# A change to a kernel

A Trainium2 kernel in raw Bass. Each change is traced through the code before it is run; then its result is given, and at the end why.

## The inputs

From the reference program:

~~~python
kernel_name = 'mk_decoder_postln_d1_seqx_r2_2adac8'
~~~

The reference program's inputs, by name, type and shape:

~~~text
x: float32 [16, 224, 512]
ctx_1024: float32 [16, 750, 512]
L0_attn_ln_gamma: float32 [512]
L0_attn_ln_beta: float32 [512]
L0_attn_w_qkv: float32 [512, 3072]
L0_attn_w_out: float32 [1024, 512]
L0_attn_log_temp: float32 [1]
L0_xattn_Wq: float32 [512, 512]
L0_xattn_bq: float32 [512]
L0_xattn_Wk: float32 [512, 512]
L0_xattn_bk: float32 [512]
L0_xattn_Wv: float32 [512, 512]
L0_xattn_bv: float32 [512]
L0_xattn_We: float32 [512, 512]
L0_xattn_be: float32 [512]
L0_ffn_ln1_weight: float32 [512]
L0_ffn_ln1_bias: float32 [512]
L0_ffn_ln2_weight: float32 [512]
L0_ffn_ln2_bias: float32 [512]
L0_ffn_qkv_weight: float32 [768, 512]
L0_ffn_proj_weight: float32 [512, 512]
L0_ffn_router_weight: float32 [512, 8]
L0_ffn_moe_w1: float32 [8, 512, 1024]
L0_ffn_moe_w2: float32 [8, 1024, 512]
~~~

## The kernel

This version passes the check below. Parts that the changes do not touch are left out, as marked.

~~~python
import math
from contextlib import ExitStack, contextmanager
import concourse.bass as bass
from concourse import mybir
F32 = mybir.dt.float32
BF16 = mybir.dt.bfloat16
I32 = mybir.dt.int32
U32 = mybir.dt.uint32
I16 = mybir.dt.int16
U8 = mybir.dt.uint8
ALU = mybir.AluOpType
ACT = mybir.ActivationFunctionType
AX = mybir.AxisListType
# ... lines 14 to 17 left out
P = 128
NB, NS, D = 16, 224, 512
T = NB * NS
TT = T // P
KC = D // P
H1, DH1 = 16, 64
IN1 = H1 * DH1
# ... lines 25 to 29 left out
BT = 3
ROW = D + 8
EPS = 1e-5
LG = 4
# ... lines 34 to 44 left out
            def _(pool):
                for s in self.used:
                    pool.sem_clear(s)
# ... lines 48 to 53 left out
            def _(pool):
                for s in self.used:
                    pool.sem_clear(s)
# ... lines 57 to 60 left out
    def link(self, ins):
        ins.then_inc(self.sem, 1)
        self.n += 1
        self.eng.wait_ge(self.sem, self.base + self.n)
# ... lines 65 to 72 left out
def decoder_kernel(nc, a, out):
    V, S, G, PE = nc.vector, nc.scalar, nc.gpsimd, nc.tensor
    ctx = ExitStack()
    phase = Phases(nc)
    with ctx:
# ... lines 78 to 83 left out
        def sb(name, shape, dt=F32, st=ctx, side="low"):
# ... lines 85 to 109 left out
        x_d = a["x"].rearrange("b n d -> (b n) d")
# ... lines 111 to 113 left out
        x1_d = scratch("x_after_attn", (T, D))
# ... lines 115 to 117 left out
        E, FF = 8, 1024
# ... lines 119 to 124 left out
        part = own("part_max", [P, 64])
# ... lines 126 to 128 left out
        psum = ps("psum", [P, 8, D])
        names = {}
        def col(name):
            i = names.setdefault(name, len(names))
            return sc[:, i:i + 1]
        with phase("const", "zero", "id", "ch") as (block, (zero, idn, ch)):
            @block.gpsimd
            def _(pool):
                G.memset(ident[:, :], 0.0).then_inc(zero, 1)
                G.memset(ones[:, :], 1.0)
                pool.wait_ge(zero, 1)
                G.affine_select(out=ident[:, :], in_=ident[:, :], compare_op=ALU.not_equal, fill=1.0, base=0,
                                pattern=[[-1, P]], channel_multiplier=1).then_inc(idn, 1)
            @block.vector
            def _(dve):
                dve.wait_ge(idn, 1)
                V.tensor_copy(identb[:, :], ident[:, :])
                V.memset(sc[:, :], 0.0).then_inc(ch, 1)
                V.memset(part[:, :], 0.0)
                dve.wait_ge(ch, 1)
                V.memset(col("eps"), EPS)
        def scale_of(name, partials):
            with phase("sc" + name, "red", "all", "ch") as (block, (red_done, all_done, chs)):
                @block.vector
                def _(dve):
                    V.tensor_reduce(red[:, 0:1], partials, axis=AX.X, op=ALU.max).then_inc(red_done, 1)
                    dve.wait_ge(all_done, 1)
                    pot_scale(nc, Chain(dve, chs), red[:, 1:2], col("s_" + name), col("i_" + name), t8)
                @block.gpsimd
                def _(pool):
                    pool.wait_ge(red_done, 1)
                    G.partition_all_reduce(red[:, 1:2], red[:, 0:1], P, RMAX).then_inc(all_done, 1)
        def absolute_scale(name, partials, unit):
            with phase("ab" + name, "red", "all", "ch") as (block, (red_done, all_done, chs)):
                @block.vector
                def _(dve):
                    V.tensor_reduce(red[:, 0:1], partials, axis=AX.X, op=ALU.max).then_inc(red_done, 1)
                    dve.wait_ge(all_done, 1)
                    ch = Chain(dve, chs)
                    ch.link(V.tensor_scalar(red[:, 1:2], red[:, 1:2], col(unit), None, ALU.mult))
                    pot_scale(nc, ch, red[:, 1:2], col("s_" + name), col("i_" + name), t8)
# ... lines 170 to 175 stand in the diff
                    G.partition_all_reduce(red[:, 1:2], red[:, 0:1], P, RMAX).then_inc(all_done, 1)
        def products(name, factors):
            with phase("pr" + name, "ch") as (block, (chs,)):
                @block.vector
                def _(dve):
                    ch = Chain(dve, chs)
                    ch.link(V.tensor_copy(col(name), factors[0]))
                    for f in factors[1:]:
                        ch.link(V.tensor_scalar(col(name), col(name), f, None, ALU.mult))
        def statistics(eng, rows, stat, sts, chs, var_done, std_done):
            dve = eng
            with dve.Fori(0, TT // LG) as i:
                ch = Chain(dve, sts, i * 3)
                for q in range(LG):
                    done = V.bn_stats(parts[:, q, :], rows[:, bass.ts(i * LG + q, 1), :].rearrange("p a d -> p (a d)"))
# ... lines 191 to 195 left out
                ch.link(V.tensor_copy(stat[:, bass.ts(i, LG), 6:8], moments[:, :, :]))
            inverse_deviations(dve, stat, chs, var_done, std_done)
        def inverse_deviations(dve, stat, chs, var_done, std_done):
            V.tensor_copy(stat[:, :, 0], stat[:, :, 7]).then_inc(var_done, 1)
            dve.wait_ge(std_done, 1)
            ch = Chain(dve, chs)
            ch.link(V.reciprocal(stat[:, :, 2], stat[:, :, 1]))
            ch.link(V.tensor_tensor(stat[:, :, 3], stat[:, :, 2], stat[:, :, 2], ALU.mult))
            ch.link(V.tensor_scalar(stat[:, :, 4], stat[:, :, 7], col("eps"), -0.5, ALU.add, ALU.mult))
            ch.link(V.tensor_tensor(stat[:, :, 3], stat[:, :, 3], stat[:, :, 4], ALU.mult))
            ch.link(V.tensor_scalar(stat[:, :, 3], stat[:, :, 3], 1.5, None, ALU.add))
            ch.link(V.tensor_tensor(stat[:, :, 2], stat[:, :, 2], stat[:, :, 3], ALU.mult))
        def deviations(act, stat, var_done, std_done):
            act.wait_ge(var_done, 1)
            S.activation(stat[:, :, 1], stat[:, :, 0], ACT.Sqrt, bias=col("eps"), scale=1.0).then_inc(std_done, 1)
# ... lines 211 to 213 left out
                def _(dve):
                    statistics(dve, rows, stat, sts, chs, var_done, std_done)
                @block.scalar
                def _(act):
                    deviations(act, stat, var_done, std_done)
        def normalised(prefix, rows, stat, then=None, measured=False):
            per = 1 if then is None else 1 + then.steps
            with phase(prefix, "st", "ch", "var", "std") as (block, (sts, chs, var_done, std_done)):
                @block.vector
                def _(dve):
                    if not measured:
                        statistics(dve, rows, stat, sts, chs, var_done, std_done)
                    with dve.Fori(0, TT // LG) as i:
                        ch = Chain(dve, chs, i * per + (0 if measured else 6))
                        tiles = [rows[:, bass.ts(i * LG + q, 1), :].rearrange("p a d -> p (a d)") for q in range(LG)]
# ... lines 229 to 236 left out
                def _(act):
                    if not measured:
                        deviations(act, stat, var_done, std_done)
        L1 = ExitStack()
        open_arena("arena_1", SBUF, L1)
        outw_q = sb("w_out_ints", [P, IN1 // P, D], BF16, L1)
        L1a = ExitStack()
        qkvw_q = sb("w_qkv_ints", [P, KC, 3 * IN1], BF16, L1a)
        NCH1 = TT // LG
        IO = IN1 // P
# ... lines 247 to 257 left out
        LX = ExitStack()
        X = sb("x_rows", [P, TT, D], F32, LX, "high")
        stat = sb("ln_stat", [P, TT, 8], F32, LX, "high")
        with ExitStack() as st:
# ... lines 262 to 266 left out
            lv = sb("weight_levels", [P, 2, IO * D], I16, st)
            pieces = sb("ln_parts_of_rows", [P, TT, 6], F32, st)
            maxima = sb("maxima_by_partition", [P, 2, 8], F32, st)
            steps = sb("scale_steps_of_two", [P, 4, 2], F32, st)
            with phase("s1", "g", "o", "r1", "r2", "r3", "a1", "a2", "a3", "var", "std", "rdy", "nrm", "wl", "wc", "ch",
                       *[f"x{i}" for i in range(NCH1)], *[f"w{k}" for k in range(KC)]) as (block, (
                    g_in, o_in, gb_red, w_red, h_red, gb_all, w_all, h_all, var_done, std_done, scale_ready, normed, w_levelled, w_cast, chs, *ins)):
                x_in, w_in = ins[:NCH1], ins[NCH1:]
                def chunk(i):
                    return slice(i * LG, (i + 1) * LG)
                @block.sync
                def _(sp):
                    sp.dma_start(gb[:, 0, :], a["L0_attn_ln_gamma"].partition_broadcast(P)).then_inc(g_in, 16)
                    sp.dma_start(gb[:, 1, :], a["L0_attn_ln_beta"].partition_broadcast(P)).then_inc(g_in, 16)
                    sp.dma_start(col("temp_log"), a["L0_attn_log_temp"].partition_broadcast(P)).then_inc(g_in, 16)
                    for i in range(NCH1):
                        sp.dma_start(X[:, chunk(i), :], x_d.rearrange("(t p) d -> p t d", p=P)[:, chunk(i), :]).then_inc(x_in[i], 16)
                    for k in range(KC):
                        sp.dma_start(qkvw[:, k, :], a["L0_attn_w_qkv"].rearrange("(k p) n -> p k n", p=P)[:, k, :]).then_inc(w_in[k], 16)
                    sp.dma_start(outw[:, :].rearrange("p (k n) -> p k n", k=IO), a["L0_attn_w_out"].rearrange("(k p) n -> p k n", p=P)).then_inc(o_in, 16)
                @block.gpsimd
                def _(pool):
                    pool.wait_ge(gb_red, 1)
                    G.partition_all_reduce(maxima[:, 1, 0:2], maxima[:, 0, 0:2], P, RMAX).then_inc(gb_all, 1)
                    pool.wait_ge(w_red, 1)
                    G.partition_all_reduce(maxima[:, 1, 2:4], maxima[:, 0, 2:4], P, RMAX).then_inc(w_all, 1)
                    pool.wait_ge(h_red, 1)
                    G.partition_all_reduce(maxima[:, 1, 4:5], maxima[:, 0, 4:5], P, RMAX).then_inc(h_all, 1)
                @block.scalar
                def _(act):
                    act.wait_ge(var_done, 1)
                    S.activation(stat[:, :, 1], stat[:, :, 7], ACT.Sqrt, bias=col("eps"), scale=1.0).then_inc(std_done, 1)
                    act.wait_ge(scale_ready, 1)
                    for i in range(NCH1):
                        for t in range(i * LG, (i + 1) * LG):
                            done = S.activation(X[:, t, :], X[:, t, :], ACT.Identity, bias=stat[:, t, 5:6], scale=stat[:, t, 2:3])
                        done.then_inc(normed, 1)
                    for k in range(KC):
                        act.wait_ge(w_levelled, k + 1)
                        S.copy(qkvw_q[:, k, :], lv[:, k % 2, 0:3 * IN1]).then_inc(w_cast, 1)
                    act.wait_ge(w_levelled, KC + 1)
                    S.copy(outw_q[:, :, :].rearrange("p k n -> p (k n)"), lv[:, KC % 2, :]).then_inc(w_cast, 1)
                @block.vector
                def _(dve):
# ... lines 311 to 315 left out
                    for i in range(NCH1):
                        dve.wait_ge(x_in[i], 16)
# ... lines 318 to 323 left out
                    dve.sem_inc(var_done, 1)
# ... lines 325 to 332 left out
                    dve.wait_ge(std_done, 1)
# ... lines 334 to 338 left out
                    V.scalar_tensor_tensor(stat[:, :, 5], stat[:, :, 6], -1.0, stat[:, :, 2], ALU.mult, ALU.mult).then_inc(scale_ready, 1)
                    def scaled(i):
                        dve.wait_ge(normed, i + 1)
# ... lines 342 to 351 left out
                    V.tensor_reduce(maxima[:, 0, 2:3], part[:, 0:KC], axis=AX.X, op=ALU.max).then_inc(w_red, 1)
# ... lines 353 to 355 left out
                    for k in range(2):
                        V.tensor_scalar(lv[:, k, 0:3 * IN1], qkvw[:, k, :], col("i_wqkv"), None, ALU.mult).then_inc(w_levelled, 1)
                    for i in range(KC + 1, NCH1):
                        scaled(i)
                    V.tensor_reduce(maxima[:, 0, 4:5], part[:, 8:8 + NCH1], axis=AX.X, op=ALU.max).then_inc(h_red, 1)
                    for k in range(2, KC):
                        dve.wait_ge(w_cast, k - 1)
                        V.tensor_scalar(lv[:, k % 2, 0:3 * IN1], qkvw[:, k, :], col("i_wqkv"), None, ALU.mult).then_inc(w_levelled, 1)
# ... lines 364 to 383 left out
                    V.tensor_scalar(lv[:, KC % 2, :], outw[:, :], col("i_wout"), None, ALU.mult).then_inc(w_levelled, 1)
# ... lines 385 to 388 left out
        OCS = 3
        SETS = NOC // OCS
        with ExitStack() as st:
            lv = sb("h_levels", [P, 2, D], I16, st)
            hb = sb("h_ints", [P, 2, D], BF16, st)
            zeros = sb("zeros", [P, ROW], F32, st)
            with phase("hq", "z", "zd", "hl", "hb", "tr", "tm", "mm", "mt") as (block, (
                    zero, zeroed, levelled, h_ready, tr_ready, hT_ready, mm_done, max_taken)):
                @block.gpsimd
                def _(pool):
                    G.memset(zeros[:, :], 0.0).then_inc(zero, 1)
                @block.sync
                def _(sp):
                    sp.wait_ge(zero, 1)
                    sp.dma_start(xs_d.rearrange("(p a) d -> p a d", p=P), zeros[:, :].unsqueeze(1).broadcast_to([P, SLOTS // P, ROW])).then_inc(zeroed, 16)
                    sp.dma_start(base_d[T:T + BT * P, :].rearrange("(t p) d -> p t d", p=P),
                                 zeros[:, 0:D].unsqueeze(1).broadcast_to([P, BT, D])).then_inc(zeroed, 16)
                    sp.wait_ge(zeroed, 32)
# ... lines 407 to 409 left out
                def _(dve):
                    def rows_of(n):
                        if n >= 2:
                            dve.wait_ge(h_ready, n - 1)
                        V.tensor_scalar(lv[:, n % 2, :], X[:, n, :], col("i_h"), FLOOR, ALU.mult, ALU.add).then_inc(levelled, 1)
                    def set_of(j, i):
                        m = j * SETS + i
                        dve.wait_ge(mm_done, m + 1)
                        at = 2 + OCS * (m % 2)
                        V.tensor_reduce(part[:, m:m + 1], psum[:, at:at + OCS, :], axis=AX.XY, op=ALU.max, apply_absolute_value=True).then_inc(max_taken, 1)
# ... lines 420 to 427 left out
                def _(act):
                    def ints(n):
                        act.wait_ge(levelled, n + 1)
                        if n >= 2:
                            act.wait_ge(tr_ready, n - 1)
                        S.copy(hb[:, n % 2, :], lv[:, n % 2, :]).then_inc(h_ready, 1)
                    def moved(n):
                        act.wait_ge(tr_ready, n + 1)
                        S.copy(hT[:, :, n * P:(n + 1) * P], psum[:, n % 2, :].bitcast(BF16)[:, 0:D].rearrange("p (k n) -> p k n", k=KC)).then_inc(hT_ready, 1)
# ... lines 437 to 443 left out
                def _(pe):
                    def rows_of(n):
# ... lines 446 to 448 left out
                        for k in range(KC):
                            last = PE.transpose(psum[:, n % 2, :].bitcast(BF16)[:, k * P:(k + 1) * P], hb[:, n % 2, k * P:(k + 1) * P], identb[:, :])
                        last.then_inc(tr_ready, 1)
                    def set_of(j, i):
# ... lines 453 to 455 left out
                        if m >= 2:
                            pe.wait_ge(max_taken, m - 1)
                        for c in range(OCS):
                            oc = i * OCS + c
                            for k in range(KC):
                                last = PE.matmul(psum[:, 2 + OCS * (m % 2) + c, :], qkvw_q[:, k, oc * P:(oc + 1) * P], hT[:, k, j * D:(j + 1) * D],
                                                 start=(k == 0), stop=(k == KC - 1))
                        last.then_inc(mm_done, 1)
# ... lines 464 to 470 left out
        LX.close()
        products("raw", [col("s_h"), col("s_wqkv")])
        absolute_scale("qkv", part[:, 0:NBLK * SETS], "raw")
        QK = ExitStack()
        qk = sb("qk_ints_T", [P, 2 * IN1 // P, T], BF16, QK, "high")
        with ExitStack() as st:
            NPAIR = H1 // 2
            PIECES = ((0, 2), (2, 4), (4, 6), (6, NBLK))
            UN = 2 * len(PIECES)
            lv = sb("qk_levels", [P, 2, 2, D], I16, st)
            dmx = sb("dots_max_by_pair_and_batch", [P, NPAIR * NB], F32, st)
# ... lines 482 to 496 stand in the diff
                    def products_of(m):
                        oc, (lo, hi) = piece(m)
                        if m >= 2:
                            pe.wait_ge(lv_ready, m - 1)
                        for k in range(KC):
                            for j in range(lo, hi):
                                last = PE.matmul(psum[:, 2 * (m % 2) + j - lo, :], qkvw_q[:, k, oc * P:(oc + 1) * P], hT[:, k, j * D:(j + 1) * D],
                                                 start=(k == 0), stop=(k == KC - 1))
                        last.then_inc(mm_done, 1)
                    def dots_of(p, b):
                        d = p * NB + b
                        if b == 0:
                            pe.wait_ge(moved, p * UN + UN)
                        if d >= 2:
                            pe.wait_ge(max_taken, d - 1)
                        for half in range(2):
                            for j in range(2):
                                at = slice(DH1 * j, DH1 * (j + 1))
                                rows = slice(b * NS + half * HALF, b * NS + (half + 1) * HALF)
# ... lines 516 to 531 stand in the diff
                        at = 4 + 2 * (d % 2)
                        V.tensor_reduce(dmx[0:HALF, d:d + 1], psum[0:HALF, at:at + 2, 0:2 * NS], axis=AX.XY, op=ALU.max,
# ... lines 534 to 546 stand in the diff
            vb = sb("v_ints", [HALF, 2, IN1], BF16, st)
            with phase("vq", "mm", "lv", "vr", "lf", "s0", "s1") as (block, (mm_done, lv_ready, v_ready, lv_free, st0, st1)):
                stored = (st0, st1)
                @block.tensor
                def _(pe):
                    with pe.Fori(0, 2 * NB // 2) as pair:
                        i = pair * 2
                        for u in range(2):
                            pe.wait_ge(lv_ready, i + u + 1)
                            for j in range(2):
                                for k in range(KC):
                                    last = PE.matmul(psum[0:HALF, 2 * u + j, :], hT[:, k, bass.ts(i + u, HALF)],
                                                     qkvw_q[:, k, 2 * IN1 + j * D:2 * IN1 + (j + 1) * D],
                                                     start=(k == 0), stop=(k == KC - 1))
                            last.then_inc(mm_done, 1)
                @block.vector
                def _(dve):
                    dve.sem_inc(lv_ready, 2)
                    with dve.Fori(0, 2 * NB // 2) as pair:
                        i = pair * 2
                        for u in range(2):
                            dve.wait_ge(mm_done, i + u + 1)
                            dve.wait_ge(lv_free, i + u + 1)
                            V.tensor_scalar(vlv[:, u, :], psum[0:HALF, 2 * u:2 * u + 2, :].rearrange("p a n -> p (a n)"),
                                            col("off_qkv")[0:HALF], col("c_qkv")[0:HALF], ALU.add, ALU.mult).then_inc(lv_ready, 1)
                @block.scalar
                def _(act):
                    act.sem_inc(lv_free, 2)
                    for s in stored:
                        act.sem_inc(s, 16)
                    with act.Fori(0, 2 * NB // 2) as pair:
                        i = pair * 2
                        for u in range(2):
                            act.wait_ge(lv_ready, i + u + 3)
                            act.wait_ge(stored[u], i * 8 + 16)
                            S.copy(vb[:, u, :], vlv[:, u, :]).then_inc(lv_free, 1)
                @block.sync
                def _(sp):
                    with sp.Fori(0, 2 * NB // 2) as pair:
                        i = pair * 2
                        for u in range(2):
                            sp.wait_ge(lv_free, i + u + 3)
                            sp.dma_start(v_d[bass.ds(i + u, 1)].rearrange("a p n -> p (a n)"), vb[:, u, :]).then_inc(stored[u], 16)
                    for s in stored:
                        sp.wait_ge(s, 16 * (NB + 1))
# ... lines 592 to 608 left out
            def _(dve):
                ch = Chain(dve, chs)
                ch.link(V.tensor_scalar(col("minus_s_d"), col("s_d"), -1.0, None, ALU.mult))
                ch.link(V.tensor_scalar(col("minus_c_d"), col("c_d"), -1.0, None, ALU.mult))
                ch.link(V.tensor_scalar(col("below"), col("c_d"), -0.5, 0.5, ALU.mult, ALU.add))
        with ExitStack() as st:
# ... lines 615 to 620 left out
            with phase("dq", "g0", "g1", "us", "mm", "rr", "rl", "tp", "lv", "ex", "rs", "s0", "s1") as (block, (
# ... lines 622 to 627 left out
                def _(pe):
                    pe.sem_inc(used, 2)
                    with pe.Fori(0, NB // 2) as pair:
                        i = pair * 2
                        for u in range(2):
                            pe.wait_ge(staged[u], stage_count(i, u))
                            for pr in range(NP):
                                pe.wait_ge(lv_ready, (i + u) * NP + pr + 1)
# ... lines 636 to 641 left out
                                last.then_inc(mm_done, 1)
                            pe.wait_ge(mm_done, (i + u) * NP + NP)
                            pe.sem_inc(used, 1)
                @block.vector
                def _(dve):
                    def largest(b, pr):
                        n = b * NP + pr
                        dve.wait_ge(mm_done, n + 1)
                        V.tensor_reduce(rmf[:, pr % 2, :], pair_psum(pr).rearrange("p h (a n) -> p h a n", a=2), axis=AX.X, op=ALU.max).then_inc(max_found, 1)
                    def below_largest(b, u, pr):
# ... lines 652 to 656 left out
                        V.scalar_tensor_tensor(
# ... lines 658 to 660 left out
                            ALU.mult, ALU.add).then_inc(lv_ready, 1)
# ... lines 662 to 668 left out
                    dve.sem_inc(lv_ready, DB)
# ... lines 670 to 672 left out
                def _(pool):
                    for n in range(NB * NP):
                        pool.wait_ge(max_found, n + 1)
                        G.tensor_scalar(rm16[:, n % 2, :], rmf[:, n % 2, :], col("off_d")[0:HALF], col("c_d")[0:HALF],
                                        ALU.add, ALU.mult).then_inc(max_levelled, 1)
                        pool.wait_ge(max_levelled, n + 1)
                        if n >= 2:
                            pool.wait_ge(lv_ready, n - 1 + DB)
                        G.tensor_scalar(top_g[:, n % 2, :], rm16[:, n % 2, :], col("below")[0:HALF], 1.0, ALU.add, ALU.mult).then_inc(top_ready, 1)
                @block.scalar
                def _(act):
                    act.sem_inc(exp_done, 2 * NP)
                    with act.Fori(0, NB // 2) as pair:
                        i = pair * 2
                        for u in range(2):
                            for pr in range(NP):
                                n = (i + u) * NP + pr
                                act.wait_ge(lv_ready, n + 1 + DB)
                                act.wait_ge(exp_done, n + (2 * NP - 1))
                                for j in range(4):
                                    h = 2 * pr + j // 2
                                    last = S.activation(junk[:, pr % 2, j, :], d8[:, u, h, (j % 2) * NS:(j % 2 + 1) * NS], ACT.Exp,
                                                        scale=col("minus_s_d")[0:HALF],
# ... lines 696 to 698 left out
                            S.copy(rsum[:, bass.ts(i + u, 1), :].rearrange("p a n -> p (a n)"), rs_g[:, u, :]).then_inc(sum_kept, 1)
                @block.sync
                def _(sp):
                    def stage_in(b, u):
                        sp.wait_ge(used, b + 1)
                        fence(sp)
                        sp.dma_start(stage[:, u, :, :], qk[:, :, bass.ts(b, NS)]).then_inc(staged[u], 16)
                    def store(b, u):
                        sp.wait_ge(lv_ready, b * NP + (NP + DB))
# ... lines 708 to 726 left out
            def _(dve):
                ch = Chain(dve, chs)
                ch.link(V.reciprocal(ra[:, :, :], rsum[:, :, :]))
                ch.link(V.memset(part[:, :], 0.0))
                ch.link(V.tensor_reduce(part[0:HALF, 0:1], ra[:, :, :], axis=AX.XY, op=ALU.max))
# ... lines 732 to 734 left out
            def _(dve):
                V.tensor_scalar(ra[:, :, :], ra[:, :, :], col("i_a")[0:HALF], None, ALU.mult)
                V.memset(col("minus_aoff"), -AOFF)
        OT = ExitStack()
        oT = sb("out_ints_T", [P, IN1 // P, T], F32, OT, "high")
        with ExitStack() as st:
# ... lines 741 to 751 left out
            with phase("av", "l0", "l1", "sm", "ex", "ab", "tr", "at", "pv", "kp") as (block, (
# ... lines 753 to 757 left out
                def _(sp):
                    with sp.Fori(0, NB // 2) as pair:
                        for u in range(2):
                            b = pair * 2 + u
                            sp.wait_ge(exp_done, b * NP + NP)
                            sp.wait_ge(pv_done, b * NP + NP)
                            fence(sp)
                            sp.dma_start(d8[:, u, :, :].rearrange("p h n -> p (h n)"),
                                         d_d[bass.ds(b, 1)].rearrange("a p n -> p (a n)")).then_inc(loaded[u], 16)
                            sp.dma_start(vb[:, u, :, :], v_d[bass.ds(b * 2, 2)].rearrange("a p n -> p a n")).then_inc(loaded[u], 16)
                @block.scalar
                def _(act):
                    def keep(b, pr):
                        n = b * NP + pr
                        act.wait_ge(pv_done, n + 1 + 2 * NP)
                        S.copy(oT[:, pr, bass.ts(b, NS)], psum[:, 4 + pr % 4, 0:NS]).then_inc(kept, 1)
                    def body(b, u, first):
                        act.wait_ge(loaded[u], load_count(b, u))
                        for pr in range(NP):
                            n = b * NP + pr
                            act.wait_ge(a_ready, n + 1)
                            S.activation(e[:, pr % 2, :, :], d8[:, u, 2 * pr:2 * pr + 2, :], ACT.Exp,
                                         scale=col("minus_s_d")[0:HALF]).then_inc(exp_done, 1)
# ... lines 781 to 815 left out
                def _(pe):
                    def values(b, u, pr):
# ... lines 818 to 820 left out
                        for j in range(2):
                            h = 2 * pr + j
                            for mt in range(2):
                                last = PE.matmul(psum[DH1 * j:DH1 * j + DH1, 4 + pr % 4, 0:NS], vb[:, u, mt, h * DH1:(h + 1) * DH1],
                                                 aT[:, pr % 2, j, mt * NS:(mt + 1) * NS], start=(mt == 0), stop=(mt == 1))
                        last.then_inc(pv_done, 1)
                    def body(b, u, first):
                        pe.wait_ge(loaded[u], load_count(b, u))
                        for pr in range(NP):
# ... lines 830 to 833 left out
                            for j in range(2):
                                for mt in range(2):
                                    for half in range(2):
                                        at = j * 2 * NS + mt * NS + half * HALF
                                        last = PE.transpose(psum[0:HALF, pr % 2, :].bitcast(BF16)[:, at:at + HALF],
                                                            ab[:, pr % 2, j, half * NS + mt * HALF:half * NS + (mt + 1) * HALF],
                                                            identb[0:HALF, 0:HALF])
                            last.then_inc(tr_ready, 1)
                            if not (first and pr < 1):
                                values(b if pr >= 1 else b - 1, u if pr >= 1 else 1 - u, (pr - 1) % NP)
                    pe.sem_inc(pv_done, 2 * NP)
                    loop1(pe, body)
                    values(NB - 1, (NB - 1) % 2, NP - 1)
        with phase("om", "ch") as (block, (chs,)):
            @block.vector
            def _(dve):
                for k in range(IN1 // P):
# ... lines 851 to 860 stand in the diff
                        dve.wait_ge(mm_done, c + 1)
                        V.tensor_reduce(part[:, c:c + 1], psum[:, c % 2 * LG:(c % 2 + 1) * LG, :], axis=AX.XY, op=ALU.max,
                                        apply_absolute_value=True).then_inc(max_taken, 1)
                    for c in range(NCH1):
                        rows = slice(c * LG * P, (c + 1) * LG * P)
                        if c >= 1:
                            dve.wait_ge(oq_ready, c)
                        V.tensor_scalar(lv[:, :, :], oT[:, :, rows], col("off_o"), col("c_o"), ALU.add, ALU.mult).then_inc(levelled, 1)
                        dve.wait_ge(levelled, c + 1)
                        V.tensor_copy(oq[:, :, rows], lv[:, :, :]).then_inc(oq_ready, 1)
                        if c >= 1:
                            largest(c - 1)
                    largest(NCH1 - 1)
                @block.tensor
                def _(pe):
                    for c in range(NCH1):
# ... lines 877 to 919 stand in the diff
                    def scales(i):
                        at = stat[:, chunk(i), :]
                        dve.wait_ge(std_done, i + 1)
                        ch.link(V.reciprocal(at[:, :, 2], at[:, :, 1]))
                        ch.link(V.tensor_tensor(at[:, :, 3], at[:, :, 2], at[:, :, 2], ALU.mult))
                        ch.link(V.tensor_tensor(at[:, :, 3], at[:, :, 3], at[:, :, 4], ALU.mult))
# ... lines 926 to 944 stand in the diff
                        if i >= 1:
                            scales(i - 1)
                    dve.wait_ge(var_done, NCH1)
# ... lines 948 to 964 stand in the diff
        GH = P // DH2
        NG2 = H2 // GH
        NK = NCTX + 2
        HC = NK // 2
        TP = MT // 2
        r2_d = scratch("xattn_rows", (T, D))
        Wh = {n: own(f"W{n}_high", [P, KC, D], F32R, L2) for n in "qkv"}
        Wl = {n: own(f"W{n}_rest", [P, KC, D], F32R, L2) for n in "qkv"}
        ctxT_h, ctxT_l = (own("ctx_T_" + n, [P, KC, NK], F32R, L2) for n in ("high", "rest"))
        x1T_h, x1T_l = (own("x1_T_" + n, [P, KC, NS], F32R, L2) for n in ("high", "rest"))
# ... lines 975 to 978 left out
        bias = sb("bias_qk_by_partition", [P, 2, NG2], F32, L2)
# ... lines 980 to 994 left out
        def rows_of_x1(b):
            return x1_d[bass.ts(b, NS), :].rearrange("(t p) d -> p t d", p=HALF)
        with ExitStack() as st:
            W = {n: sb(f"W{n}", [P, KC, D], F32, st) for n in "qkv"}
            with phase("w2", "w", "h", "z", "be", "bf", "r") as (block, (w_in, high, zeroed, be_mm, be_read, rows_in)):
                @block.sync
                def _(sp):
# ... lines 1002 to 1004 left out
                    for j, n in enumerate("qk"):
                        sp.dma_start(bias[:, j, :], a["L0_xattn_b" + n].rearrange("(g p) -> p g", p=P), allow_slow_non_contiguous=True).then_inc(w_in, 16)
# ... lines 1007 to 1014 left out
                def _(act):
                    act.wait_ge(w_in, 16 * 8)
                    for n in "qkv":
                        S.copy(Wh[n][:, :, :], W[n][:, :, :]).then_inc(high, 1)
                @block.tensor
                def _(pe):
                    pe.wait_ge(w_in, 16 * 8)
                    for k in range(KC):
                        last = PE.matmul(psum[0:HALF, 0, :], bvT[:, k:k + 1].broadcast_to([P, HALF]), We[:, k, :], start=(k == 0), stop=(k == KC - 1))
                    last.then_inc(be_mm, 1)
                @block.vector
                def _(dve):
                    V.memset(nmx[:, :, :, :], 0.0)
                    V.memset(onesb[:, :], 1.0)
                    dve.wait_ge(be_mm, 1)
                    V.tensor_tensor(be[:, :], psum[0:HALF, 0, :], be[:, :], ALU.add)
                    for i, n in enumerate("qkv"):
                        dve.wait_ge(high, i + 1)
                        V.tensor_tensor(Wl[n][:, :, :], W[n][:, :, :], Wh[n][:, :, :].bitcast(F32), ALU.subtract)
# ... lines 1034 to 1087 left out
        with phase("x2", "c", "x", "y0", "y1", "yb", "cmm", "chi", "clo", "qmm", "qhi", "qmv", "kmm", "khi", "kmv", "vmm", "vmv", "rmm", "rfr", "nmx", "tmm", "tmv",
# ... lines 1089 to 1116 left out
            def _(sp):
                def load_rows(b):
# ... lines 1119 to 1121 left out
                    sp.dma_start(x1_r[:, :, :], rows_of_x1(b)).then_inc(x_in, 16)
# ... lines 1123 to 1168 left out
            def _(pe):
# ... lines 1170 to 1175 left out
                def unit(kind, i, at, b, u):
# ... lines 1177 to 1182 left out
                    elif kind == C:
                        if i == 0:
                            pe.wait_ge(ctx_in, b * 16 + 16)
                        if i == MT:
                            pe.wait_ge(x_in, b * 16 + 16)
# ... lines 1188 to 1342 left out
            def _(act):
                def unit(kind, i, at, b, u):
                    if kind == M:
                        act.wait_ge(t_mm, b * NG2 + (i + 1))
                        S.copy(mxT[:, :], psum[:, at, :].bitcast(BF16)[:, 0:NS]).then_inc(t_moved, 1)
# ... lines 1348 to 1352 left out
                    elif kind == Q:
                        act.wait_ge(q_mm, b * NG2 + (i + 1))
                        S.activation(qT_h[:, i, :], psum[:, at, 0:NS], ACT.Identity, bias=bias[:, 0, i:i + 1], scale=1.0).then_inc(q_high, 1)
                    elif kind == K:
                        act.wait_ge(k_mm, b * (2 * NG2) + (i + 1))
                        S.activation(k_place(kT_h, i), psum[:, at, 0:HC], ACT.Identity, bias=bias[:, 1, i // 2:i // 2 + 1], scale=1.0).then_inc(k_high, 1)
                    elif kind == VV:
                        act.wait_ge(v_mm, b * NV2 + (i + 1))
                        S.copy(vR[:, u, i // 2, i % 2 * DV2:(i % 2 + 1) * DV2], psum[0:MC, at, 0:DV2]).then_inc(v_moved, 1)
                def body(b, u, first, last):
                    for g in range(NG2):
# ... lines 1364 to 1370 left out
                        for t in range(TP):
# ... lines 1372 to 1374 left out
                            S.activation(prob[:, t, :, :], score_psum(MC, 2 * NS), ACT.Exp, scale=SCALE2).then_inc(exp_done, 1)
# ... lines 1376 to 1490 left out
        with ExitStack() as st:
# ... lines 1492 to 1528 left out
            with phase("a3", "w", "pr", "wb", "w2", "io", "pp", "wm", "wv", *[f"x{i}" for i in range(RING)], "ln", "xm", "xv", "qm", "qv", "km", "kv", "vm", "vv",
# ... lines 1530 to 1533 left out
                x_in = (xi0, xi1, xi2, xi3)
# ... lines 1535 to 1697 left out
                def _(act):
# ... lines 1699 to 1716 left out
                    def deviations(n):
                        act.wait_ge(var_done, n + 1)
                        lo, hi = columns(n)
# ... lines 1720 to 1777 left out
                def _(dve):
# ... lines 1779 to 1809 left out
                    def inverse(n):
                        lo, hi = columns(n)
# ... lines 1812 to 1818 left out
                    def normed(g):
# ... lines 1820 to 1877 left out
                    def two_largest(g):
                        dve.wait_ge(l_moved, g + 1)
                        tiles = range(g * LG, (g + 1) * LG)
# ... lines 1881 to 1913 left out
        with ExitStack() as st:
# ... lines 1915 to 1917 left out
            count = sb("chosen_of_token", [P, TT, E], F32, st)
# ... lines 1919 to 1942 left out
                def _(act):
                    act.wait_ge(diff, 1)
                    S.activation(e2[:, 1, :], e2[:, 0, :], ACT.Exp).then_inc(exp2_done, 1)
                @block.tensor
                def _(pe):
                    pe.wait_ge(counted, 1)
                    PE.matmul(psum[:, 0, 0:E], earlier_p[:, :], total[:, :], start=True, stop=True).then_inc(ranked, 1)
# ... lines 1950 to 2004 left out
        yr = sb("expert_rows", [P, 2, BT, D], F32, L4)
# ... lines 2006 to 2228 left out
        with ExitStack() as st:
# ... lines 2230 to 2233 left out
            pieces = sb("final_ln_parts", [P, TT, 6], F32, st)
            with phase("cb", "ch", "var", "std", "rdy", "nrm", "o", *[f"x{i}" for i in range(NCH)]) as (block, (
                    chs, var_done, std_done, scale_ready, normed, rows_out, *x_in)):
                def chunk(i):
                    return slice(i * LG, (i + 1) * LG)
                @block.sync
                def _(sp):
                    for i in range(NCH):
                        sp.dma_start(xf[:, chunk(i), :], base_rows[:, chunk(i), :]).then_inc(x_in[i], 16)
                    for i in range(NCH):
                        sp.wait_ge(normed, i + 1)
                        for j in range(NJ):
                            sp.dma_start(by_rows(out_d, i * LG, LG)[j], xf[j * NB:(j + 1) * NB, chunk(i), :]).then_inc(rows_out, 16)
                    sp.wait_ge(rows_out, 16 * NCH * NJ)
                @block.vector
                def _(dve):
# ... lines 2250 to 2258 left out
                    for i in range(NCH):
                        tiles = range(i * LG, (i + 1) * LG)
# ... lines 2261 to 2299 left out
~~~

## The check

Each version is built for the chip and then run in the instruction-level simulator with its race detector on. The run must end, and the outputs must be finite and agree with the reference within bounds. A version can fail by a data race, a semaphore race, a deadlock, NaN or inf, wrong values, a read of memory that it has not written, or a refusal by the build. The simulator fills memory that was never written with NaN and refuses most reads of bytes that still belong to an earlier tile.

## Change 1, to the kernel above

~~~diff
--- before.py
+++ after.py
@@ -170,6 +170,7 @@
                     ch.link(V.tensor_scalar(col("c_" + name), col(unit), col("i_" + name), None, ALU.mult))
                     ch.link(V.reciprocal(t8[:, 0:1], col("c_" + name)))
                     ch.link(V.tensor_scalar(col("off_" + name), t8[:, 0:1], -0.5, 0.5, ALU.mult, ALU.add))
+                    ch.link(V.tensor_scalar(col("low_" + name), col("c_" + name), 0.5, -0.5, ALU.mult, ALU.add))
                 @block.gpsimd
                 def _(pool):
                     pool.wait_ge(red_done, 1)
@@ -482,15 +483,17 @@
             def piece(m):
                 p, i = divmod(m, UN)
                 return p + (NPAIR if i >= len(PIECES) else 0), PIECES[i % len(PIECES)]
-            def in_order(products_of, dots_of):
+            def in_order(products_of, dots_of, products_first):
                 for m in range(UN):
                     products_of(m)
                 for p in range(NPAIR):
                     for i in range(UN):
-                        if p + 1 < NPAIR:
+                        if p + 1 < NPAIR and products_first:
                             products_of((p + 1) * UN + i)
                         for b in range(i * NB // UN, (i + 1) * NB // UN):
                             dots_of(p, b)
+                        if p + 1 < NPAIR and not products_first:
+                            products_of((p + 1) * UN + i)
             with phase("qd", "mm", "lv", "mv", "dm", "mt", "cl") as (block, (mm_done, lv_ready, moved, d_mm, max_taken, cleared)):
                 @block.tensor
                 def _(pe):
@@ -516,16 +519,13 @@
                                 last = PE.matmul(psum[0:HALF, 4 + 2 * (d % 2) + j, half * NS:(half + 1) * NS], qk[at, p, rows],
                                                  qk[at, NPAIR + p, b * NS:(b + 1) * NS], start=True, stop=True)
                         last.then_inc(d_mm, 1)
-                    in_order(products_of, dots_of)
+                    in_order(products_of, dots_of, True)
                 @block.vector
                 def _(dve):
                     def products_of(m):
                         oc, (lo, hi) = piece(m)
-                        dve.wait_ge(mm_done, m + 1)
-                        if m >= 2:
-                            dve.wait_ge(moved, m - 1)
-                        V.tensor_scalar(lv[:, m % 2, 0:hi - lo, :], psum[:, 2 * (m % 2):2 * (m % 2) + hi - lo, :], col("off_qkv"), col("c_qkv"),
-                                        ALU.add, ALU.mult).then_inc(lv_ready, 1)
+                        dve.wait_ge(lv_ready, m + 1)
+                        V.tensor_copy(qk[:, oc, lo * D:hi * D], lv[:, m % 2, 0:hi - lo, :].rearrange("p a n -> p (a n)")).then_inc(moved, 1)
                     def dots_of(p, b):
                         d = p * NB + b
                         dve.wait_ge(d_mm, d + 1)
@@ -534,13 +534,16 @@
                                         apply_absolute_value=True).then_inc(max_taken, 1)
                     V.memset(dmx[:, :], 0.0).then_inc(cleared, 1)
                     dve.wait_ge(cleared, 1)
-                    in_order(products_of, dots_of)
+                    in_order(products_of, dots_of, False)
                 @block.scalar
                 def _(act):
                     for m in range(NPAIR * UN):
                         oc, (lo, hi) = piece(m)
-                        act.wait_ge(lv_ready, m + 1)
-                        S.copy(qk[:, oc, lo * D:hi * D], lv[:, m % 2, 0:hi - lo, :].rearrange("p a n -> p (a n)")).then_inc(moved, 1)
+                        act.wait_ge(mm_done, m + 1)
+                        if m >= 2:
+                            act.wait_ge(moved, m - 1)
+                        S.activation(lv[:, m % 2, 0:hi - lo, :], psum[:, 2 * (m % 2):2 * (m % 2) + hi - lo, :], ACT.Identity,
+                                     bias=col("low_qkv"), scale=col("c_qkv")).then_inc(lv_ready, 1)
             products("dots_raw", [col("s_qkv"), col("s_qkv"), col("temp")])
             absolute_scale("d", dmx[:, :], "dots_raw")
             vlv = sb("v_levels", [HALF, 2, IN1], I16, st)
@@ -851,10 +854,29 @@
                     V.tensor_reduce(part[:, k:k + 1], oT[:, k, :], axis=AX.X, op=ALU.max, apply_absolute_value=True)
         products("out_raw", [col("s_a"), col("s_qkv")])
         absolute_scale("o", part[:, 0:IN1 // P], "out_raw")
-        oq = sb("out_levels_T", [P, IN1 // P, T], BF16, L1)
+        def chunk_in_place(c, first, count):
+            return oT[:, first:first + count, c * LG * P:(c + 1) * LG * P]
+        def x_chunk(c):
+            return chunk_in_place(c, 0, LG)
+        def y_chunk(c):
+            return chunk_in_place(c, LG, LG)
+        def rows_of_x(table, i):
+            return table.rearrange("(t p) d -> p t d", p=P)[:, i * LG:(i + 1) * LG, :]
         with ExitStack() as st:
+            oq = sb("out_levels_T", [P, IN1 // P, T], BF16, st)
             lv = sb("out_levels", [P, IN1 // P, LG * P], I16, st)
-            with phase("ow", "lv", "oq", "mm", "ym") as (block, (levelled, oq_ready, mm_done, max_taken)):
+            with phase("ow", "lv", "oq", "mm", "ym", "yk", "x") as (block, (levelled, oq_ready, mm_done, max_taken, y_kept, x_in)):
+                @block.sync
+                def _(sp):
+                    for c in range(NCH1):
+                        sp.wait_ge(levelled, c + 1)
+                        sp.dma_start(x_chunk(c), rows_of_x(x_d, c)).then_inc(x_in, 16)
+                    sp.wait_ge(x_in, 16 * NCH1)
+                @block.scalar
+                def _(act):
+                    for c in range(NCH1):
+                        act.wait_ge(mm_done, c + 1)
+                        S.copy(y_chunk(c), psum[:, c % 2 * LG:(c % 2 + 1) * LG, :]).then_inc(y_kept, 1)
                 @block.vector
                 def _(dve):
                     def largest(c):
@@ -877,43 +899,30 @@
                         pe.wait_ge(oq_ready, c + 1)
                         if c >= 2:
                             pe.wait_ge(max_taken, c - 1)
+                            pe.wait_ge(y_kept, c - 1)
                         for t in range(LG):
                             n = c * LG + t
                             for k in range(IN1 // P):
                                 last = PE.matmul(psum[:, c % 2 * LG + t, :], oq[:, k, n * P:(n + 1) * P], outw_q[:, k, :],
                                                  start=(k == 0), stop=(k == IN1 // P - 1))
                         last.then_inc(mm_done, 1)
-        OT.close()
         products("y_raw", [col("s_o"), col("s_wout")])
         absolute_scale("y", part[:, 0:NCH1], "y_raw")
         with ExitStack() as st:
-            X = sb("x_rows", [P, TT, D], F32, st)
-            ylv = sb("y_levels", [P, LG, D], I16, st)
+            LEVELS_AHEAD = 2
+            ylv = sb("y_levels", [P, LEVELS_AHEAD, LG, D], I16, st)
             stat = sb("ln_stat", [P, TT, 8], F32, st)
             pieces = sb("ln_parts_of_rows", [P, TT, 6], F32, st)
-            with phase("yl", "mm", "yr", "ch", "var", "std", "rdy", "nrm", "o", *[f"x{i}" for i in range(NCH1)]) as (block, (
-                    mm_done, y_read, chs, var_done, std_done, scale_ready, normed, rows_out, *x_in)):
+            with phase("yl", "yl", "xy", "ch", "var", "std", "rdy", "nrm", "o") as (block, (
+                    y_levelled, added, chs, var_done, std_done, scale_ready, normed, rows_out)):
                 def chunk(i):
                     return slice(i * LG, (i + 1) * LG)
-                def rows_of_x(table, i):
-                    return table.rearrange("(t p) d -> p t d", p=P)[:, chunk(i), :]
                 @block.sync
                 def _(sp):
                     for i in range(NCH1):
-                        sp.dma_start(X[:, chunk(i), :], rows_of_x(x_d, i)).then_inc(x_in[i], 16)
-                    for i in range(NCH1):
                         sp.wait_ge(normed, i + 1)
-                        sp.dma_start(rows_of_x(x1_d, i), X[:, chunk(i), :]).then_inc(rows_out, 16)
+                        sp.dma_start(rows_of_x(x1_d, i), x_chunk(i)).then_inc(rows_out, 16)
                     sp.wait_ge(rows_out, 16 * NCH1)
-                @block.tensor
-                def _(pe):
-                    for n in range(TT):
-                        if n >= 8:
-                            pe.wait_ge(y_read, n - 7)
-                        for k in range(IN1 // P):
-                            last = PE.matmul(psum[:, n % 8, :], oq[:, k, n * P:(n + 1) * P], outw_q[:, k, :],
-                                             start=(k == 0), stop=(k == IN1 // P - 1))
-                        last.then_inc(mm_done, 1)
                 @block.vector
                 def _(dve):
                     ch = Chain(dve, chs)
@@ -926,19 +935,13 @@
                         ch.link(V.scalar_tensor_tensor(at[:, :, 2], at[:, :, 3], 1.5, at[:, :, 2], ALU.add, ALU.mult))
                         V.scalar_tensor_tensor(at[:, :, 5], at[:, :, 6], -1.0, at[:, :, 2], ALU.mult, ALU.mult).then_inc(scale_ready, 1)
                     for i in range(NCH1):
-                        tiles = range(i * LG, (i + 1) * LG)
-                        for t in tiles:
-                            dve.wait_ge(mm_done, t + 1)
-                            V.tensor_scalar(ylv[:, t % LG, :], psum[:, t % 8, :], col("off_y"), col("c_y"), ALU.add, ALU.mult).then_inc(y_read, 1)
-                        dve.wait_ge(y_read, (i + 1) * LG)
-                        dve.wait_ge(x_in[i], 16)
-                        for t in tiles:
-                            done = V.scalar_tensor_tensor(X[:, t, :], ylv[:, t % LG, :], col("s_y"), X[:, t, :], ALU.mult, ALU.add)
+                        dve.wait_ge(y_levelled, i + 1)
+                        V.scalar_tensor_tensor(x_chunk(i), ylv[:, i % LEVELS_AHEAD, :, :], col("s_y"), x_chunk(i), ALU.mult, ALU.add).then_inc(added, 1)
+                        dve.wait_ge(added, i + 1)
+                        for t in range(LG):
+                            done = V.bn_stats(pieces[:, i * LG + t, :], x_chunk(i)[:, t, :])
                         ch.link(done)
-                        for t in tiles:
-                            done = V.bn_stats(pieces[:, t, :], X[:, t, :])
-                        ch.link(done)
-                        for t in tiles:
+                        for t in range(i * LG, (i + 1) * LG):
                             done = V.bn_aggr(stat[:, t, 6:8], pieces[:, t, :])
                         ch.link(done)
                         V.tensor_scalar(stat[:, chunk(i), 4], stat[:, chunk(i), 7], col("eps"), -0.5, ALU.add, ALU.mult).then_inc(var_done, 1)
@@ -948,17 +951,26 @@
                     scales(NCH1 - 1)
                 @block.scalar
                 def _(act):
+                    def level(i):
+                        if i >= LEVELS_AHEAD:
+                            act.wait_ge(added, i - LEVELS_AHEAD + 1)
+                        S.activation(ylv[:, i % LEVELS_AHEAD, :, :], y_chunk(i), ACT.Identity, bias=col("low_y"), scale=col("c_y")).then_inc(y_levelled, 1)
                     def normalise(i):
                         act.wait_ge(scale_ready, i + 1)
                         for t in range(i * LG, (i + 1) * LG):
-                            done = S.activation(X[:, t, :], X[:, t, :], ACT.Identity, bias=stat[:, t, 5:6], scale=stat[:, t, 2:3])
+                            done = S.activation(x_chunk(i)[:, t % LG, :], x_chunk(i)[:, t % LG, :], ACT.Identity, bias=stat[:, t, 5:6], scale=stat[:, t, 2:3])
                         done.then_inc(normed, 1)
+                    for i in range(LEVELS_AHEAD):
+                        level(i)
                     for i in range(NCH1):
                         act.wait_ge(var_done, i + 1)
                         S.activation(stat[:, chunk(i), 1], stat[:, chunk(i), 7], ACT.Sqrt, bias=col("eps"), scale=1.0).then_inc(std_done, 1)
+                        if i + LEVELS_AHEAD < NCH1:
+                            level(i + LEVELS_AHEAD)
                         if i >= 1:
                             normalise(i - 1)
                     normalise(NCH1 - 1)
+        OT.close()
         L1.close()
         L2 = ExitStack()
         SCALE2 = 1.0 / math.sqrt(DH2)
~~~

### Trace

1. Inventory in diff order.
 - `absolute_scale`: one more linked op writes `low_<name>`, so there is a new `sc` column each for qkv, d, o, y.
 - `in_order`: new flag `products_first`; PE passes True, DVE passes False.
 - qd phase: ACT now moves PSUM banks 0-3 to `lv` (`lv_ready`); DVE moves `lv` to `qk` (`moved`).
 - ow phase: `oq` goes from `L1` to `st`. SP loads x into `oT[:, 0:4, chunk]`, ACT copies psum into `oT[:, 4:8, chunk]`, semaphores `y_kept` and `x_in` are new, and PE has an added wait.
 - `OT.close()` moves to after the yl phase.
 - yl phase: matmuls and `X` are removed, `ylv` becomes [P,2,4,512], `y_levelled` and `added` are new, ACT levels.

2. `low = 0.5*c - 0.5`. The old form is (x + off)*c with off = 0.5 - 0.5/c, which is x*c - 0.5 + 0.5c. The new form x*c + low is the same number. The linked write of `c_` precedes the read, and every later op in the chain is linked. `low_qkv` and `low_y` are written by `absolute_scale("qkv", …)` and `absolute_scale("y", …)`, phases before their reads. The width of `sc` is left out, so whether four more columns fit is not visible.

3. qd handshake. PE product m waits `lv_ready >= m-1` for m >= 2: m=2 waits 1, meaning ACT has read banks 0-1 of m=0. ACT m waits `mm_done >= m+1` and `moved >= m-1`: m=2 waits for DVE to have emptied `lv` slot 0. DVE waits `lv_ready >= m+1`. The last piece has width 1 (6 to 7) and `lv` is read over the same width. Each semaphore has one incrementing engine. Closed by these waits.

4. Do the two different orders deadlock? UN=8, NB=16, so two dots follow each i. Take p=0, i=4, m=12 on PE: it needs `lv_ready` 11, so ACT product 10, so `moved` 9, so DVE product 8. DVE runs that after dots 0 and 1, which PE issued at i=0. At the border, PE runs dots(0,14) and (0,15), then product 16: `lv_ready` 15, ACT 14, `moved` 13, DVE product 12, after dots up to 9; all issued. Then `dots_of(1,0)` waits `moved >= 16`: DVE product 15 follows dots 14 and 15 of p=0, already issued, and ACT 15 needs only `moved` 14. PE dots d wait `max_taken >= d-1`, and DVE takes dots before that i's product. DVE product 8+i waits ACT, which waits PE product 8+i, issued before the dots of i. At p=7 no products remain. No cycle.

5. `qk` hazards. DVE writes columns oc = p+1 or p+1+8 while PE reads p and p+8. PE reads p only after `pe.wait_ge(moved, p * UN + UN)`. The columns written meanwhile are disjoint, so they need no order, and that wait orders the reads of p after its writes.

6. Operand rules. ACT reads one or two PSUM banks, writes int16 in SBUF, with [P,1] bias and scale. ACT may read PSUM. An int16 output of ACT is new in the printed lines; the Trainium skill does not say how ACT rounds to integers. If it rounds to nearest like the DVE form, values agree. The affine is one fused step, so it does not lose bits against add-then-multiply.

7. ow, alias of `oT`. DVE reads `oT[:, :, rows]` for chunk c and increments `levelled`. SP waits `levelled >= c+1` before x lands in `oT[:, 0:4, 512c:512c+512]`. For c=0 it waits 1, for c=6 it waits 7. Chunks are disjoint, so DVE's read of c+1 is untouched. ACT's write of `oT[:, 4:8, …]` waits `mm_done >= c+1`, which follows `oq_ready`, which follows `levelled`. The earlier maxima of `oT` belong to the om phase. SP ends on `x_in >= 112`, the total of seven DMAs, so no partial count is used.

8. PSUM reuse: PE at c=2 waits `max_taken >= 1` and `y_kept >= 1`, both readers of banks 0-3. At c=6 it waits 5 and 5, covering chunk 4. Closed.

9. Do two engines read one bank at once? After `mm_done` 7, DVE runs `largest(6)` and ACT runs `S.copy(y_chunk(6), psum…)` on banks 0-3, with no wait between them. The Trainium skill's PSUM page says ScalarE-read with VectorE-read on one bank and quadrant raises `PSUM_COLLISION` and mostly returns wrong data. On the chip this is a real hazard. The check is the simulator's race detector, and whether it counts two reads as a conflict is not shown. Neither access writes PSUM, so bytes in a simulator would be right. This stays the open suspicion.

10. Space. ow holds the same tiles as before, among them `oT` 114688 B, `oq` 57344, `lv` 8192, `outw_q` 8192. yl holds, in place of `oq` and `lv`, `ylv` 8192, `stat` 896, `pieces` 672: below the old ow sum. `OT` sits on the high side and closes before `L1`.

11. yl handshake. ACT levels 0 and 1 up front. DVE i=0 waits `y_levelled` 1, adds into `x_chunk(0)`, waits `added` 1, runs `bn_stats` and `bn_aggr`, raises `var_done`. ACT i=0 takes the square root, then `level(2)` waits `added >= 1`, freeing slot 0. DVE i=1 raises `var_done` 2, then `scales(0)` waits `std_done` 1. ACT i=1 levels 3, then `normalise(0)` waits `scale_ready` 1. At i=4 `level(6)` waits `added` 5; i=5 and 6 level none, and `normalise(6)` follows DVE's `scales(6)`. No cycle.

12. yl hazards. `normalise(i)` writes `x_chunk(i)` after `scale_ready`, which follows that chunk's linked statistics. SP stores after `normed >= i+1`, one increment per four in-order activations. `y_chunk` and x were completed in the ow phase. Row mapping: psum bank t of chunk c is token (4c+t)*128+p, and x uses the same "(t p)". Names and targets match: 8 and 8, and 6 and 6 in ow. The removed `mm_done`, `y_read` and `x_in` waits lost their producers together.

13. Weighing: reuse, ordering and arithmetic close. The riskiest new access is ACT's overwrite of `oT`, closed by `act.wait_ge(mm_done, c + 1)`. What remains is the concurrent PSUM read of step 9, which would be a bank conflict (B) if the detector counts reads against reads; next come ACT's int16 rounding and the unseen width of `sc`. With no write unordered, a pass is expected, with real doubt.

Verdict before the run: it passes the check (chance of passing: 63 in 100).

### Result

The version failed with a data race.

~~~text
PsumBankConflict: PSUM bank conflict (core 0): Activation READ(psum) and the earlier DVE READ(psum) both use PSUM bank 0, partitions 0-31, and nothing orders them: the earlier instruction is DVE instruction #1434 and engine Activation is only synchronized with DVE instructions through #1431.
Prior Instruction I-6748 : DVE TensorReduce wait:S[ow_mm]>=1 out=[dt.float32@part_max_set:[[64, 128], [1, 1]]] in=[dt.float32@psum_set:[[4096, 128], [512, 4], [1, 512]]] op=AluOpType.max axis=AxisListType.XY apply_absolute_value=True  update:S[ow_ym]++1
Current Instruction I-6725 : ACT TensorCopy wait:S[ow_mm]>=1 out=[dt.float32@arena_1_set+36864:[[51200, 128], [3584, 4], [1, 512]]] in=[dt.float32@psum_set:[[4096, 128], [1, 2048]]]  update:S[ow_yk]++1
~~~

## Trying a fix

Step 9 left this open. The prior read is DVE's `largest(0)` (I-6748, `S[ow_mm]>=1`); the current one is ACT's `S.copy` to `y_chunk(0)` (I-6725, same wait). Both use bank 0. ACT must also wait for `max_taken`, count `c + 1`, leaving DVE unchanged.

~~~diff
--- before.py
+++ after.py
@@ -877,4 +877,5 @@
                     for c in range(NCH1):
                         act.wait_ge(mm_done, c + 1)
+                        act.wait_ge(max_taken, c + 1)
                         S.copy(y_chunk(c), psum[:, c % 2 * LG:(c % 2 + 1) * LG, :]).then_inc(y_kept, 1)
                 @block.vector
~~~

ACT copy c now follows `largest(c)`, and the next DVE read of those banks, `largest(c + 2)`, already follows PE's `y_kept >= c + 1`. PE's product c needs only copy c-2, whose maximum DVE takes after producing `oq` of chunk c-1, so no cycle forms; the last copy needs count 7, which `largest(6)` supplies. In qd each bank has one reader and yl reads no PSUM. ACT's int16 rounding and later values remain the risk. Chance of passing: 86 in 100.

The patched version passed the check.

The run confirms that ordering ACT's copy after DVE's reduce removes the conflict, and that the values agree; the patched version was not run on a chip. The patch cures the fault. It has a side effect: for c below 6, copy c also waits behind the `oq` work of chunk c+1, which DVE does before `largest(c)`. The forecast's "needs only copy c-2" is too narrow: PE's product c also waits for `oq_ready` and `max_taken`.

## Why change 1 failed

The deciding rule is in the message and on the PSUM page of the Trainium skill: two engines must not access one bank and quadrant at once, reads included. A shared producer semaphore starts both readers and orders neither.

Before the change the reduce was the only PSUM reader of the ow phase, and PE's wait on `max_taken` kept the next matmul off its banks. On a chip, whether these two reads overlap is a matter of timing.

The trace in hindsight. Step 9 found the pair and cited the right rule, then left it open because "Neither access writes PSUM, so bytes in a simulator would be right". Step 13 turned that into "With no write unordered, a pass is expected". The race detector judges order, not bytes, and the check fails a version for a race even where its values are right; with the skill page counting reads against reads, a failure was the better forecast.

Step 9 also placed the pair only at `largest(6)`, after `mm_done` 7. It stands at every chunk, and the message meets it at chunk 0.

The semaphore counts of steps 3, 4 and 11, the byte sums of step 10 and the name counts of step 12 hold on recount.

To carry over. When a change adds a second engine's access to a PSUM bank and quadrant, look for waits that order the two accesses against each other, directly or through another engine; sharing one producer semaphore, and both being waited for by the next matmul, does not order them, and two reads do conflict.
